# First full DLRM tower: gathers, per-sample Gram matrices through TensorE, DRAM regrouping of pairs, three-layer MLP, pipelined over four batch tiles with hand-placed semaphores

A Trainium2 kernel in raw Bass, reviewed for correctness before it was run.

## The reference

~~~python
import numpy as np
import jax
import jax.numpy as jnp
def _softmax(x, axis=-1):
    return jax.nn.softmax(x, axis=axis)
def _gelu(x):
    return jax.nn.gelu(x, approximate=True)
def _silu(x):
    return jax.nn.silu(x)
def _sigmoid(x):
    return jax.nn.sigmoid(x)
def _layernorm(x, axis=-1, eps=1e-05):
    m = jnp.mean(x, axis=axis, keepdims=True)
    v = jnp.var(x, axis=axis, keepdims=True)
    return (x - m) / jnp.sqrt(v + eps)
def _scatter_add(tgt, idx, src, axis=0):
    return tgt.at[idx].add(src)
def _segment_sum(src, seg, n):
    return jax.ops.segment_sum(src, seg, n)
kernel_name = 'mk_dlrm_tower_d1_rec_r8_bf24d7'
def setup_inputs(seed: int=0):
    np.random.seed(seed)
    _w = jnp.asarray
    def _rec_inputs():
        import jax
        import jax.numpy as jnp
        _tk = jax.random.key(seed)
        ids = jnp.stack([jax.random.randint(jax.random.fold_in(_tk, 200 + f), (512,), 0, v, jnp.int32) for f, v in enumerate([1000, 12500, 1250, 1250, 1250, 1250, 1000, 12500, 1000, 1250, 1000, 1000, 12500, 125000, 12500, 1000, 12500, 1000, 12500, 12500, 1000, 1000, 12500, 1000, 1000, 1250])], axis=1)
        tbl_0 = 0.05 * jax.random.normal(jax.random.fold_in(_tk, 500 + 0), (1000, 128), jnp.float32)
        tbl_1 = 0.05 * jax.random.normal(jax.random.fold_in(_tk, 500 + 1), (12500, 128), jnp.float32)
        tbl_2 = 0.05 * jax.random.normal(jax.random.fold_in(_tk, 500 + 2), (1250, 128), jnp.float32)
        tbl_3 = 0.05 * jax.random.normal(jax.random.fold_in(_tk, 500 + 3), (1250, 128), jnp.float32)
        tbl_4 = 0.05 * jax.random.normal(jax.random.fold_in(_tk, 500 + 4), (1250, 128), jnp.float32)
        tbl_5 = 0.05 * jax.random.normal(jax.random.fold_in(_tk, 500 + 5), (1250, 128), jnp.float32)
        tbl_6 = 0.05 * jax.random.normal(jax.random.fold_in(_tk, 500 + 6), (1000, 128), jnp.float32)
        tbl_7 = 0.05 * jax.random.normal(jax.random.fold_in(_tk, 500 + 7), (12500, 128), jnp.float32)
        tbl_8 = 0.05 * jax.random.normal(jax.random.fold_in(_tk, 500 + 8), (1000, 128), jnp.float32)
        tbl_9 = 0.05 * jax.random.normal(jax.random.fold_in(_tk, 500 + 9), (1250, 128), jnp.float32)
        tbl_10 = 0.05 * jax.random.normal(jax.random.fold_in(_tk, 500 + 10), (1000, 128), jnp.float32)
        tbl_11 = 0.05 * jax.random.normal(jax.random.fold_in(_tk, 500 + 11), (1000, 128), jnp.float32)
        tbl_12 = 0.05 * jax.random.normal(jax.random.fold_in(_tk, 500 + 12), (12500, 128), jnp.float32)
        tbl_13 = 0.05 * jax.random.normal(jax.random.fold_in(_tk, 500 + 13), (125000, 128), jnp.float32)
        tbl_14 = 0.05 * jax.random.normal(jax.random.fold_in(_tk, 500 + 14), (12500, 128), jnp.float32)
        tbl_15 = 0.05 * jax.random.normal(jax.random.fold_in(_tk, 500 + 15), (1000, 128), jnp.float32)
        tbl_16 = 0.05 * jax.random.normal(jax.random.fold_in(_tk, 500 + 16), (12500, 128), jnp.float32)
        tbl_17 = 0.05 * jax.random.normal(jax.random.fold_in(_tk, 500 + 17), (1000, 128), jnp.float32)
        tbl_18 = 0.05 * jax.random.normal(jax.random.fold_in(_tk, 500 + 18), (12500, 128), jnp.float32)
        tbl_19 = 0.05 * jax.random.normal(jax.random.fold_in(_tk, 500 + 19), (12500, 128), jnp.float32)
        tbl_20 = 0.05 * jax.random.normal(jax.random.fold_in(_tk, 500 + 20), (1000, 128), jnp.float32)
        tbl_21 = 0.05 * jax.random.normal(jax.random.fold_in(_tk, 500 + 21), (1000, 128), jnp.float32)
        tbl_22 = 0.05 * jax.random.normal(jax.random.fold_in(_tk, 500 + 22), (12500, 128), jnp.float32)
        tbl_23 = 0.05 * jax.random.normal(jax.random.fold_in(_tk, 500 + 23), (1000, 128), jnp.float32)
        tbl_24 = 0.05 * jax.random.normal(jax.random.fold_in(_tk, 500 + 24), (1000, 128), jnp.float32)
        tbl_25 = 0.05 * jax.random.normal(jax.random.fold_in(_tk, 500 + 25), (1250, 128), jnp.float32)
        _rk = jax.random.fold_in(_tk, 7)
        r_dense_features = -0.000520686 + 1.00062 * jax.random.normal(jax.random.fold_in(_rk, 101), (512, 128), jnp.float32)
        W_top1 = 0.0405887 * jax.random.normal(jax.random.fold_in(_tk, 801), (607, 512), jnp.float32)
        W_top2 = 0.0441942 * jax.random.normal(jax.random.fold_in(_tk, 802), (512, 256), jnp.float32)
        W_top3 = 0.0625 * jax.random.normal(jax.random.fold_in(_tk, 803), (256, 1), jnp.float32)
        b_top1 = jnp.zeros((512,), jnp.float32)
        b_top2 = jnp.zeros((256,), jnp.float32)
        return (r_dense_features, ids, tbl_0, tbl_1, tbl_2, tbl_3, tbl_4, tbl_5, tbl_6, tbl_7, tbl_8, tbl_9, tbl_10, tbl_11, tbl_12, tbl_13, tbl_14, tbl_15, tbl_16, tbl_17, tbl_18, tbl_19, tbl_20, tbl_21, tbl_22, tbl_23, tbl_24, tbl_25, W_top1, b_top1, W_top2, b_top2, W_top3)
    r_dense_features, ids, tbl_0, tbl_1, tbl_2, tbl_3, tbl_4, tbl_5, tbl_6, tbl_7, tbl_8, tbl_9, tbl_10, tbl_11, tbl_12, tbl_13, tbl_14, tbl_15, tbl_16, tbl_17, tbl_18, tbl_19, tbl_20, tbl_21, tbl_22, tbl_23, tbl_24, tbl_25, W_top1, b_top1, W_top2, b_top2, W_top3 = _rec_inputs()
    def _L0_rec_setup():
        import jax, jax.numpy as jnp
        import numpy as np
        NUM_SPARSE = 26
        EMBED_DIM = 128
        BATCH = 2048
        key = jax.random.key(seed)
        k1, k2 = jax.random.split(key)
        dense_features = jax.random.normal(k1, (BATCH, EMBED_DIM), dtype=jnp.float32)
        sparse_features = jax.random.normal(k2, (BATCH, NUM_SPARSE, EMBED_DIM), dtype=jnp.float32)
        return {'dense_features': dense_features, 'sparse_features': sparse_features}
    _L0_rec_all = _L0_rec_setup()
    _L0_rec_in = {k: v for k, v in _L0_rec_all.items() if k in ()}
    del _L0_rec_all
    return {'r_dense_features': r_dense_features, 'ids': ids, 'tbl_0': tbl_0, 'tbl_1': tbl_1, 'tbl_2': tbl_2, 'tbl_3': tbl_3, 'tbl_4': tbl_4, 'tbl_5': tbl_5, 'tbl_6': tbl_6, 'tbl_7': tbl_7, 'tbl_8': tbl_8, 'tbl_9': tbl_9, 'tbl_10': tbl_10, 'tbl_11': tbl_11, 'tbl_12': tbl_12, 'tbl_13': tbl_13, 'tbl_14': tbl_14, 'tbl_15': tbl_15, 'tbl_16': tbl_16, 'tbl_17': tbl_17, 'tbl_18': tbl_18, 'tbl_19': tbl_19, 'tbl_20': tbl_20, 'tbl_21': tbl_21, 'tbl_22': tbl_22, 'tbl_23': tbl_23, 'tbl_24': tbl_24, 'tbl_25': tbl_25, 'W_top1': W_top1, 'b_top1': b_top1, 'W_top2': W_top2, 'b_top2': b_top2, 'W_top3': W_top3}
def reference(r_dense_features, ids, tbl_0, tbl_1, tbl_2, tbl_3, tbl_4, tbl_5, tbl_6, tbl_7, tbl_8, tbl_9, tbl_10, tbl_11, tbl_12, tbl_13, tbl_14, tbl_15, tbl_16, tbl_17, tbl_18, tbl_19, tbl_20, tbl_21, tbl_22, tbl_23, tbl_24, tbl_25, W_top1, b_top1, W_top2, b_top2, W_top3):
    import jax
    import jax.numpy as jnp
    def _L0_rec_ref(dense_features, sparse_features):
        import jax, jax.numpy as jnp
        import numpy as np
        NUM_SPARSE = 26
        EMBED_DIM = 128
        BATCH = 2048
        F = NUM_SPARSE + 1
        combined = jnp.concatenate([dense_features[:, None, :], sparse_features], axis=1)
        interactions = jnp.einsum('bfd,bgd->bfg', combined, combined)
        iu, ju = jnp.triu_indices(F, k=1)
        interactions_flat = interactions[:, iu, ju]
        return jnp.concatenate([dense_features, interactions_flat], axis=1)
    e = jnp.stack([tbl_0[ids[:, 0]], tbl_1[ids[:, 1]], tbl_2[ids[:, 2]], tbl_3[ids[:, 3]], tbl_4[ids[:, 4]], tbl_5[ids[:, 5]], tbl_6[ids[:, 6]], tbl_7[ids[:, 7]], tbl_8[ids[:, 8]], tbl_9[ids[:, 9]], tbl_10[ids[:, 10]], tbl_11[ids[:, 11]], tbl_12[ids[:, 12]], tbl_13[ids[:, 13]], tbl_14[ids[:, 14]], tbl_15[ids[:, 15]], tbl_16[ids[:, 16]], tbl_17[ids[:, 17]], tbl_18[ids[:, 18]], tbl_19[ids[:, 19]], tbl_20[ids[:, 20]], tbl_21[ids[:, 21]], tbl_22[ids[:, 22]], tbl_23[ids[:, 23]], tbl_24[ids[:, 24]], tbl_25[ids[:, 25]]], axis=1)
    z = _L0_rec_ref(r_dense_features, e)
    z = z.reshape(z.shape[0], -1)
    h = jnp.concatenate([z, r_dense_features], axis=1)
    h = jnp.maximum(h @ W_top1 + b_top1, 0.0)
    h = jnp.maximum(h @ W_top2 + b_top2, 0.0)
    y = h @ W_top3
    return y
_drawn_inputs = setup_inputs
def setup_inputs(seed=0):
    import zlib
    import numpy as np
    out = dict(_drawn_inputs(seed))
    spreads = {'b_top1': (0.0, 0.1), 'b_top2': (0.0, 0.1)}
    factors = {}
    for name, (base, spread) in spreads.items():
        noise = np.random.default_rng([zlib.crc32(name.encode()), seed]).standard_normal(out[name].shape)
        drawn = base * np.exp(spread * noise) if base else spread * noise
        out[name] = jnp.asarray(drawn.astype(out[name].dtype))
    for name, factor in factors.items():
        out[name] = (out[name] * factor).astype(out[name].dtype)
    return out
~~~

## The kernel

A first version; none has passed the check yet.

The kernel computes the whole tower in one launch, 128 samples per tile and four tiles. Embedding rows are gathered by indirect DMA and transposed in quartets. They are then multiplied four samples at a time into padded 128x108 products, whose diagonal blocks are the Gram matrices. A cyclic layout in a DRAM scratch turns the 351 distinct pairs into three dense 117-row operands, and the duplicated dense weight rows are summed once. Each engine runs its own loop, so layers of tile t-1 overlap gathers and transposes of tile t.

~~~python
from contextlib import ExitStack
import concourse.bass as bass
from concourse import mybir
F32 = mybir.dt.float32
I32 = mybir.dt.int32
ALU = mybir.AluOpType
ACT = mybir.ActivationFunctionType
P = 128
QUAD = 32
SLOTS_PER_BANK = 4
GROUP = P // QUAD
GROUPS_PER_BANK = 4
BLOCK_BANKS = 2
BLOCK = GROUPS_PER_BANK * BLOCK_BANKS
def dlrm_tower(nc, dense, ids, tables, w_pairs, w_dense, b1, w2, b2, w3, out):
    B, D = dense.shape
    NS = len(tables)
    NF = NS + 1
    ND = (NF - 1) // 2
    NW = NF + ND
    KP, KC, H1 = w_pairs.shape
    FC = NF // KC
    H2 = w2.shape[1]
    N1, N2 = H1 // P, H2 // P
    TILES = B // P
    QUARTETS = [list(range(s, min(s + SLOTS_PER_BANK, NF))) for s in range(0, NF, SLOTS_PER_BANK)]
    NQ = len(QUARTETS)
    BLOCKS = P // (GROUP * BLOCK)
    assert D == P and B % P == 0 and NF % 2 == 1 and NF <= QUAD and KP == FC * ND
    gram_dram = nc.dram_tensor("gram_dram", (NF, NW, P), F32, kind="Internal").ap()
    with ExitStack() as ctx:
        def sb(name, shape, dt=F32):
            return ctx.enter_context(nc.sbuf_tensor(name, shape, dt))
        def psum(name, shape):
            return ctx.enter_context(nc.psum_tensor(name, shape, F32))
        def sem(name):
            return ctx.enter_context(nc.semaphore(name))
        ids_all = sb("ids_all", [P, TILES, NS], I32)
        ids_tile = sb("ids_tile", [P, NS], I32)
        rows = sb("rows", [P, NF, D])
        feat_t = sb("feat_t", [P, P, QUAD])
        dense_t = sb("dense_t", [P, P])
        identity = sb("identity", [P, P])
        gram = sb("gram", [NF, NF, P])
        pairs = sb("pairs", [KP, KC, P])
        w_pairs_sb = sb("w_pairs_sb", [KP, KC, H1])
        w_dense_sb = sb("w_dense_sb", [P, 2, H1])
        w_dense_sum = sb("w_dense_sum", [P, H1])
        w2_sb = sb("w2_sb", [P, N1, H2])
        w3_sb = sb("w3_sb", [P, N2])
        b1_sb = sb("b1_sb", [P, N1])
        b2_sb = sb("b2_sb", [P, N2])
        h1 = sb("h1", [P, N1, P])
        h2 = sb("h2", [P, N2, P])
        y_all = sb("y_all", [1, B])
        transposed_ps = [psum(f"transposed_ps{i}", [P, SLOTS_PER_BANK, P]) for i in range(2)]
        gram_ps = [psum(f"gram_ps{i}", [P, BLOCK_BANKS, 512]) for i in range(2)]
        h1_ps = psum("h1_ps", [P, N1, P])
        h2_ps = psum("h2_ps", [P, N2 + 1, P])
        ids_loaded = sem("ids_loaded")
        dense_loaded = sem("dense_loaded")
        weights_loaded = sem("weights_loaded")
        identity_zeroed = sem("identity_zeroed")
        identity_made = sem("identity_made")
        ids_copied = sem("ids_copied")
        quartets_begun = sem("quartets_begun")
        gathered = [sem(f"gathered{f}") for f in range(NS)]
        transposed = [sem(f"transposed{q}") for q in range(NQ)]
        evacuated = sem("evacuated")
        pads_zeroed = sem("pads_zeroed")
        weights_summed = sem("weights_summed")
        dense_t_made = sem("dense_t_made")
        gram_done = sem("gram_done")
        gram_copied = sem("gram_copied")
        gram_written = sem("gram_written")
        pairs_read = sem("pairs_read")
        layer1_done = sem("layer1_done")
        layer2_done = sem("layer2_done")
        layer3_done = sem("layer3_done")
        h1_made = sem("h1_made")
        h2_made = sem("h2_made")
        y_made = sem("y_made")
        out_written = sem("out_written")
        block = ctx.enter_context(nc.Block())
        N_WEIGHT_DMAS = 6
        @block.sync
        def _(sp):
            def load_dense(t):
                sp.wait_ge(transposed[0], t)
                sp.dma_start(rows[:, 0, :], dense[bass.ds(t * P, P), :]).then_inc(dense_loaded, 16)
            def regroup_pairs(t):
                sp.wait_ge(gram_copied, BLOCKS * (t + 1))
                sp.dma_start(gram_dram[:, 0:NF, :], gram[:, :, :]).then_inc(gram_written, 16)
                sp.dma_start(gram_dram[:, NF:NW, :], gram[:, 0:ND, :]).then_inc(gram_written, 16)
                sp.wait_ge(gram_written, 32 * (t + 1))
                sp.wait_ge(layer1_done, t)
                for c in range(KC):
                    src = bass.AP(tensor=gram_dram.tensor, offset=gram_dram.offset + (c * FC * (NW + 1) + 1) * P,
                                  ap=[[(NW + 1) * P, FC], [P, ND], [1, P]])
                    sp.dma_start(pairs[:, c, :], src).then_inc(pairs_read, 16)
            sp.dma_start(ids_all[:], ids.rearrange("(t p) f -> p t f", p=P)).then_inc(ids_loaded, 16)
            load_dense(0)
            sp.dma_start(w_pairs_sb[:], w_pairs).then_inc(weights_loaded, 16)
            sp.dma_start(w_dense_sb[:], w_dense).then_inc(weights_loaded, 16)
            sp.dma_start(w2_sb[:], w2.rearrange("(c p) n -> p c n", p=P)).then_inc(weights_loaded, 16)
            sp.dma_start(w3_sb[:], w3).then_inc(weights_loaded, 16)
            sp.dma_start(b1_sb[:], b1).then_inc(weights_loaded, 16)
            sp.dma_start(b2_sb[:], b2).then_inc(weights_loaded, 16)
            with sp.Fori(0, TILES - 1) as t:
                load_dense(t + 1)
                regroup_pairs(t)
            regroup_pairs(TILES - 1)
            sp.wait_ge(y_made, TILES)
            sp.dma_start(out, y_all[:]).then_inc(out_written, 16)
            sp.wait_ge(out_written, 16)
        @block.gpsimd
        def _(pool):
            pool.memset(identity[:], 0.0).then_inc(identity_zeroed, 1)
            pool.wait_ge(identity_zeroed, 1)
            pool.affine_select(out=identity[:], in_=identity[:], compare_op=ALU.not_equal, fill=1.0, base=0,
                               pattern=[[-1, P]], channel_multiplier=1).then_inc(identity_made, 1)
            pool.wait_ge(ids_loaded, 16)
            with pool.Fori(0, TILES) as t:
                for q, slots in enumerate(QUARTETS):
                    sparse = [slot - 1 for slot in slots if slot > 0]
                    fs = slice(sparse[0], sparse[-1] + 1)
                    pool.wait_ge(transposed[q], t)
                    pool.tensor_copy(ids_tile[:, fs], ids_all[:, bass.ds(t, 1), fs]).then_inc(ids_copied, 1)
                    pool.wait_ge(ids_copied, NQ * t + q + 1)
                    pool.sem_inc(quartets_begun, 1)
                    for f in sparse:
                        pool.indirect_dma_start(
                            rows[:, f + 1, :], None, tables[f],
                            bass.IndirectOffsetOnAxis(ap=ids_tile[:, f:f + 1], axis=0)).then_inc(gathered[f], 16)
        @block.tensor
        def _(pe):
            def transpose_quartet(t, q):
                pe.wait_ge(evacuated, NQ * t + max(q - 1, 0))
                for i, slot in enumerate(QUARTETS[q]):
                    if slot == 0:
                        pe.wait_ge(dense_loaded, 16 * (t + 1))
                    else:
                        pe.wait_ge(gathered[slot - 1], 16 * (t + 1))
                    last = nc.tensor.transpose(transposed_ps[q % 2][:, i, :], rows[:, slot, :], identity[:])
                last.then_inc(transposed[q], 1)
            def gram_block(t, k):
                pe.wait_ge(gram_copied, BLOCKS * t + max(k - 1, 0))
                for i in range(BLOCK):
                    s = GROUP * (BLOCK * k + i)
                    bank, r = divmod(i, GROUPS_PER_BANK)
                    last = nc.tensor.matmul(
                        gram_ps[k % 2][:, bank, r * GROUP * NF:(r + 1) * GROUP * NF],
                        feat_t[:, s:s + GROUP, :], feat_t[:, s:s + GROUP, 0:NF], start=True, stop=True)
                last.then_inc(gram_done, 1)
            def layers(t):
                pe.wait_ge(pairs_read, 16 * KC * (t + 1))
                pe.wait_ge(dense_t_made, t + 1)
                for n in range(N1):
                    cols = slice(n * P, (n + 1) * P)
                    nc.tensor.matmul(h1_ps[:, n, :], w_dense_sum[:, cols], dense_t[:], start=True, stop=False)
                    for c in range(KC):
                        last = nc.tensor.matmul(h1_ps[:, n, :], w_pairs_sb[:, c, cols], pairs[:, c, :],
                                                start=False, stop=c == KC - 1)
                last.then_inc(layer1_done, 1)
                pe.wait_ge(h1_made, t + 1)
                for m in range(N2):
                    for n in range(N1):
                        last = nc.tensor.matmul(h2_ps[:, m, :], w2_sb[:, n, m * P:(m + 1) * P], h1[:, n, :],
                                                start=n == 0, stop=n == N1 - 1)
                last.then_inc(layer2_done, 1)
                pe.wait_ge(h2_made, t + 1)
                for m in range(N2):
                    last = nc.tensor.matmul(h2_ps[0:1, N2, :], w3_sb[:, m:m + 1], h2[:, m, :],
                                            start=m == 0, stop=m == N2 - 1)
                last.then_inc(layer3_done, 1)
            def gram_blocks(t):
                pe.wait_ge(evacuated, NQ * (t + 1))
                for k in range(BLOCKS):
                    gram_block(t, k)
            pe.wait_ge(identity_made, 1)
            pe.wait_ge(pads_zeroed, 1)
            for q in range(NQ):
                transpose_quartet(0, q)
            gram_blocks(0)
            pe.wait_ge(weights_loaded, 16 * N_WEIGHT_DMAS)
            pe.wait_ge(weights_summed, 1)
            with pe.Fori(1, TILES) as t:
                transpose_quartet(t, 0)
                transpose_quartet(t, 1)
                layers(t - 1)
                for q in range(2, NQ):
                    transpose_quartet(t, q)
                gram_blocks(t)
            layers(TILES - 1)
        @block.vector
        def _(dve):
            dve.memset(feat_t[:, :, NF:QUAD], 0.0).then_inc(pads_zeroed, 1)
            dve.wait_ge(weights_loaded, 16 * N_WEIGHT_DMAS)
            dve.tensor_tensor(w_dense_sum[:], w_dense_sb[:, 0, :], w_dense_sb[:, 1, :], ALU.add).then_inc(weights_summed, 1)
            with dve.Fori(0, TILES) as t:
                dve.wait_ge(gram_done, BLOCKS * t)
                dve.wait_ge(dense_t_made, t)
                for q, slots in enumerate(QUARTETS):
                    dve.wait_ge(transposed[q], t + 1)
                    dve.tensor_copy(feat_t[:, :, slots[0]:slots[-1] + 1].rearrange("d s f -> d f s"),
                                    transposed_ps[q % 2][:, 0:len(slots), :]).then_inc(evacuated, 1)
                dve.wait_ge(evacuated, NQ * t + 1)
                dve.wait_ge(layer1_done, t)
                dve.tensor_copy(dense_t[:], feat_t[:, :, 0]).then_inc(dense_t_made, 1)
        @block.scalar
        def _(act):
            def copy_gram(t):
                act.wait_ge(gram_written, 32 * t)
                for k in range(BLOCKS):
                    act.wait_ge(gram_done, BLOCKS * t + k + 1)
                    ps = gram_ps[k % 2][:, :, 0:GROUPS_PER_BANK * GROUP * NF].rearrange(
                        "p b (r s g) -> p b r s g", r=GROUPS_PER_BANK, s=GROUP)
                    to = gram[:, :, GROUP * BLOCK * k:GROUP * BLOCK * (k + 1)].rearrange(
                        "f g (b r s) -> f b r s g", b=BLOCK_BANKS, s=GROUP)
                    for s in range(GROUP):
                        last = nc.scalar.copy(to[:, :, :, s, :], ps[QUAD * s:QUAD * s + NF, :, :, s, :])
                    last.then_inc(gram_copied, 1)
            def activations(t):
                act.wait_ge(layer1_done, t + 1)
                for n in range(N1):
                    last = nc.scalar.activation(h1[:, n, :], h1_ps[:, n, :], ACT.Relu, bias=b1_sb[:, n:n + 1])
                last.then_inc(h1_made, 1)
                act.wait_ge(layer2_done, t + 1)
                for m in range(N2):
                    last = nc.scalar.activation(h2[:, m, :], h2_ps[:, m, :], ACT.Relu, bias=b2_sb[:, m:m + 1])
                last.then_inc(h2_made, 1)
                act.wait_ge(layer3_done, t + 1)
                nc.scalar.copy(y_all[:, bass.ds(t * P, P)], h2_ps[0:1, N2, :]).then_inc(y_made, 1)
            act.wait_ge(weights_loaded, 16 * N_WEIGHT_DMAS)
            copy_gram(0)
            with act.Fori(1, TILES) as t:
                activations(t - 1)
                copy_gram(t)
            activations(TILES - 1)
def kernel(**inputs):
    import numpy as np
    import concourse.bacc as bacc
    from concourse.bass_utils import run_bass_kernel_spmd
    ids = np.ascontiguousarray(inputs["ids"])
    dense = np.ascontiguousarray(inputs["r_dense_features"])
    B, NS = ids.shape
    D = dense.shape[1]
    NF = NS + 1
    ND = (NF - 1) // 2
    KC = 3
    first, second = np.triu_indices(NF, k=1)
    row_of = np.zeros((NF, NF), np.int64)
    row_of[first, second] = row_of[second, first] = D + np.arange(len(first))
    f = np.arange(NF)[:, None]
    order = row_of[f, (f + 1 + np.arange(ND)[None, :]) % NF].reshape(KC, -1)
    w1 = np.asarray(inputs["W_top1"])
    H1 = w1.shape[1]
    arrays = {
        "dense": dense,
        "ids": ids,
        "w_pairs": np.ascontiguousarray(w1[order].transpose(1, 0, 2)),
        "w_dense": np.ascontiguousarray(np.stack([w1[:D], w1[D + len(first):]], axis=1)),
        "b1": np.ascontiguousarray(np.asarray(inputs["b_top1"]).reshape(-1, P).T),
        "w2": np.ascontiguousarray(inputs["W_top2"]),
        "b2": np.ascontiguousarray(np.asarray(inputs["b_top2"]).reshape(-1, P).T),
        "w3": np.ascontiguousarray(np.asarray(inputs["W_top3"]).reshape(-1, P).T),
    }
    for n in range(NS):
        arrays[f"tbl_{n}"] = np.ascontiguousarray(inputs[f"tbl_{n}"])
    nc = bacc.Bacc("TRN2", target_bir_lowering=False, num_devices=1)
    ap = {n: nc.dram_tensor(n, a.shape, mybir.dt.from_np(a.dtype), kind="ExternalInput").ap()
          for n, a in arrays.items()}
    out = nc.dram_tensor("out", (1, B), F32, kind="ExternalOutput").ap()
    dlrm_tower(nc, ap["dense"], ap["ids"], [ap[f"tbl_{n}"] for n in range(NS)], ap["w_pairs"], ap["w_dense"],
               ap["b1"], ap["w2"], ap["b2"], ap["w3"], out)
    result = run_bass_kernel_spmd(nc, [arrays], core_ids=[0])
    return result.results[0]["out"].reshape(B, 1)
~~~

## The check

The check is the build for the chip, then a run in the instruction-level simulator with its race detector on. The run must end, and the outputs must be finite and agree with the reference within bounds. The ways it can end:

A. it passes
B. a data race: two accesses to the same memory (SBUF, PSUM or DRAM) that nothing orders, a PSUM bank conflict among them
C. a semaphore race: a wait that different increments can meet, or an increment or clear that is not ordered with a wait and can change what the wait sees
D. deadlock or hang: instructions wait on each other for ever, whether the build finds the cycle, the simulator stops, or the run times out
E. NaN or inf turns up in an output or on the way
F. wrong values: finite, but they differ from the reference by more than the check allows
G. a read of memory that was never written or still holds another tile's data, or an access out of bounds
H. the build refuses the kernel: no space, an operand or instruction that the hardware rules do not allow, or a check of the builder such as low-precision accumulation
I. the chip stops the program with an error

## The review, before the run

Sizes used: NF=27, ND=13, NW=40, KC=3, FC=9, NQ=7, BLOCKS=4, TILES=4, N1=4, N2=2.

**transposed_ps (two banks).** PE waits `evacuated >= NQ * t + max(q - 1, 0)`. Quartet q needs quartet q-2 copied, which is count 7t+q-1. For q=0 and q=1 the last users are quartets 6 and 5 of the previous tile, and 7t covers both. Safe.

**feat_t.** DVE waits `gram_done >= BLOCKS * t` and `dense_t_made >= t` before overwriting, so both PE and its own earlier read are finished. PE waits `evacuated >= 7(t+1)` before the Gram blocks. Pad columns 27..31 are zeroed, with `pads_zeroed` awaited.

**dense_t.** The read of slot 0 waits for `evacuated >= 7t+1`, which is the copy that wrote it. The overwrite waits `layer1_done >= t`.

**gram_ps.** Block k waits for 4t+k-1 copies. Blocks 0 and 1 wait for 4t, which covers the previous tile's blocks 2 and 3. PE and ScalarE therefore never share a bank. Every `start=True` group in a bank is finished before the next starts. The Trainium skill's PSUM page says a start clears bits and not data, so finished neighbours survive.

**h1_ps and h2_ps.** Each is one bank. The delicate pair is the `y_all` copy of tile t-1 reading `h2_ps[0:1, N2, :]` against layer 2 of tile t. Layer 2 waits `h1_made >= t+1`, and that activation follows the copy in ScalarE order. Safe.

**rows and ids_tile.** `transposed[q] >= t` guards both. PE waited for each `gathered[f]` before transposing, so the old gather has also finished reading its ids. Each gather has its own semaphore. `dense_loaded` has one DMA in flight at a time.

**gram and gram_dram.** ScalarE waits `gram_written >= 32 * t` before rewriting `gram`. Rewriting the scratch must follow the old `pairs` reads. The chain is `pairs_read`, layer 1, `layer1_done`, `activations(t-1)`, `copy_gram(t)`, `gram_copied`, then SP. It is complete. `pairs` itself waits `layer1_done >= t`.

**Shared DMA counts.** `weights_loaded` is awaited only at 96 (six DMAs), `pairs_read` at 48(t+1) and `gram_written` at 32 per tile. All are full totals, so no partial completion can satisfy a wait. `quartets_begun` has no waiter.

**Deadlock.** SP's `load_dense(t + 1)` needs `transposed[0] >= t+1`. PE reaches that before `layers(t)`, so it does not depend on the later `regroup_pairs(t)`. PE and ScalarE both put layers of t-1 before Gram work of t. No cycle was found, and the epilogues bring every count to four tiles.

**Layout.** Sample 32k+16b+4r+s agrees between `divmod(i, GROUPS_PER_BANK)` and both rearranges. The diagonal block is `ps[QUAD * s:QUAD * s + NF, ..., s, :]`, starting on a 32-partition boundary. The scratch read starts at f·40+f+1; its largest row index is 26·41+13=1079 of 1080, and every row read was written. The cyclic order covers 27·13=351 pairs once and matches `row_of`. Weight rows 0..127 and 479..606 are the two dense parts.

**Space and numerics.** PSUM needs exactly eight banks, and SBUF use is far below the limit. There are about 55 semaphores. Arithmetic is fp32 throughout, and ids below 2^24 copy exactly.

**Least trust.** Two operand pairs differ in shape with equal element counts. `pairs[:, c, :]` is [117,128] against a source of [9,13,128]. `ids_tile[:, fs]` is [128,3] or [128,4] against `ids_all[:, bass.ds(t, 1), fs]` with an extra unit dimension. The blocking in the first lies on the DRAM side, which the Trainium skill's DMA page recommends over stepping partitions in later dimensions. A strict shape test in the builder could still refuse either. The three-dimensional stationary operand `feat_t[:, s:s + GROUP, :]` is contiguous, so it should lower as 128 columns.

Chances: A 0.68, B 0.07, C 0.04, D 0.03, E 0.01, F 0.03, G 0.03, H 0.10, I 0.01.

Forecast: A

## The result

The version passed the check.

## Why

The only evidence is one pass of the version shown; no run with a wait removed is shown. The slips named below are therefore read from the code and were not run.

**Scratch in DRAM.** SP writes `gram_dram` with two DMAs and then executes `sp.wait_ge(gram_written, 32 * (t + 1))` before the three reads into `pairs`. Both writes must land to reach 32 per tile, so no partial count can satisfy the wait. A wait for 16 less would let the reads start with only 16 of that tile's 32 increments in.

Rewriting the scratch for the next tile has no direct wait. It follows from a chain: `pairs_read`, layer 1, `layer1_done`, ScalarE's `activations(t - 1)`, then `copy_gram(t)`, then `gram_copied`, which SP awaits. PE's own order gives a second path: `layers(t - 1)` passes `pairs_read` before `gram_blocks(t)` raises `gram_done`, which `copy_gram(t)` awaits. If ScalarE alone ran `copy_gram(t)` before `activations(t - 1)`, the result would be a deadlock: ScalarE would stand at `gram_done` for tile t, and PE at `h1_made` inside `layers(t - 1)`.

**PSUM reuse.** PE waits `pe.wait_ge(gram_copied, BLOCKS * t + max(k - 1, 0))`. Block 2 of tile t needs 4t+1, which is the copy of block 0 from the same buffer. Blocks 0 and 1 need 4t, which covers the previous tile's blocks 2 and 3. Transposes use the same pattern: from quartet 2 on, quartet q awaits 7t+q-1 evacuations, so q-2 has left its bank. For blocks 2 and 3 and for quartets 2 to 6, a count one lower would let PE write a bank that may still be being read.

`h1_ps` and `h2_ps` have no counted reuse wait. In `layers`, PE passes `h1_made` and `h2_made` for one tile before starting the next. The copy into `y_all` precedes the next `h1_made` in ScalarE order, and PE awaits that before rewriting `h2_ps`.

**SBUF reuse.** The `h1` and `h2` tiles are rewritten only after ScalarE has passed `layer2_done` and `layer3_done` for the previous tile. `feat_t` is guarded by `dve.wait_ge(gram_done, BLOCKS * t)` and `dve.wait_ge(dense_t_made, t)`. `rows` and `ids_tile` are guarded by `transposed[q]`, since PE passed each `gathered` wait before transposing.

**Progress.** PE calls `layers(t - 1)` before `gram_blocks(t)`, and ScalarE calls `activations(t - 1)` before `copy_gram(t)`. Suppose PE alone had the opposite order. ScalarE would stand at `layer1_done` inside `activations(t - 1)`. PE would stand at its block 2 wait for 4t+1 copies, ahead of the layer that ScalarE awaits, and neither would move.

**Numbers.** The diagonal block `ps[QUAD * s:QUAD * s + NF, :, :, s, :]` picks partitions 32s to 32s+26 and columns of the same sample. The scratch row read is 41f+1+j, at most 1079 of 1080. Columns 27 to 39 repeat columns 0 to 12, so the modulo in `order` matches. A row step of `NW` instead of `NW + 1` would lose the cyclic shift and pair features with the wrong weights.

**Shapes.** The pass settles that the builder accepts the unequal ranks in the `pairs` DMA and the `ids_tile` copy.

**Not settled.** It is not shown whether every wait is needed. The zeroed pad columns feed only PSUM partitions that ScalarE never reads, so the output might survive without them; whether the check would is not run. `quartets_begun` has no waiter, and its purpose is not visible in the code.

## On a chip

The pass gives neither time nor the chip's behaviour under real overlap. The Trainium skill's PSUM page says that unsynchronised engines on one bank and quadrant raise an error, and that accumulation bits persist from earlier kernels; the code answers the first with semaphore waits and the second with `start` on the first matmul of every group. No chip run is shown.

## The review in hindsight

The forecast was right. The deciding step was following each reuse to the increment that proves it, including the indirect one: "The chain is `pairs_read`, layer 1, `layer1_done`, `activations(t-1)`, `copy_gram(t)`, `gram_copied`, then SP." No single wait in the code states that order. A review that checked only neighbouring waits could have reported a race or passed over the question.

There is a small gap in coverage. Under "h1_ps and h2_ps" only the `y_all` copy is worked out. The reuse of `h1_ps` itself and of the SBUF tiles `h1` and `h2` is not closed by a line, though the waits inside `layers` and `activations` close it.

The 0.10 on a builder refusal rested on the unequal shapes in the `pairs` DMA and the `ids_tile` copy. The review could not settle that from the code, and it said so; the pass settled it.

## What to carry to other kernels

In a hand-synchronised pipeline, list every buffer that a later trip rewrites and name the increment that proves its last reader is finished. Accept a chain through several engines only after checking the program order on each of them. Where several DMAs share a semaphore, check that the wait asks for the full total and that no later DMA can add to it before the counted ones have landed. When work from two tiles is interleaved, check that the engines that wait on each other place the older tile's stages in compatible order.
